# A change to a kernel

A Trainium2 kernel in raw Bass. Each change is traced through the code before it is run; then its result is given, and at the end why.

## The inputs

From the reference program:

~~~python
kernel_name = 'mk_adj_preln_d2_adj_r2_e70964'
_drawn_inputs = setup_inputs
def setup_inputs(seed: int=0):
    np.random.seed(seed)
    _w = jnp.asarray
    def _rec_inputs():
        import jax
        import jax.numpy as jnp
        _gk = jax.random.key(seed)
        x = -0.0005207 + 1.001 * jax.random.normal(jax.random.fold_in(_gk, 1), (4096, 128), jnp.float32)
        _a = jax.random.bernoulli(jax.random.fold_in(_gk, 2), 0.00195312, (4096, 4096))
        _a = jnp.logical_or(_a, jnp.swapaxes(_a, -1, -2))
        _a = jnp.logical_or(_a, jnp.eye(4096, dtype=bool))
        _af = _a.astype(jnp.float32)
        _af = _af * jax.random.uniform(jax.random.fold_in(_gk, 3), (4096, 4096), jnp.float32, 0.05, 2.05)
        adj = _af
        return (x, adj)
    x, adj = _rec_inputs()
    def _L0_gnn_setup():
        import jax, jax.numpy as jnp
        import numpy as np
        N = 4096
        D = 128
        CUTOFF = 1.0
        MU = 1.0
        SIGMA = 0.5
        def sensitivity(r, mu, sigma):
            return jnp.exp(-(1.0 / r - 1.0 / mu) ** 2 / (2.0 * sigma * sigma))
        key = jax.random.key(seed)
        k_z, k_d, k_w = jax.random.split(key, 3)
        z = jax.random.normal(k_z, (N, D), dtype=jnp.float32)
        dist_matrix = jax.random.uniform(k_d, (N, N), dtype=jnp.float32) * 2.0 + 0.05
        W = jax.random.normal(k_w, (D, D), dtype=jnp.float32)
        B = jnp.zeros((D,), dtype=jnp.float32)
        return {'z': z, 'dist_matrix': dist_matrix, 'W': W, 'B': B}
    _L0_gnn_all = _L0_gnn_setup()
    _L0_gnn_in = {k: v for k, v in _L0_gnn_all.items() if k in ('W', 'B')}
    del _L0_gnn_all
    def _L1_gnn_setup():
        import jax, jax.numpy as jnp
        import numpy as np
        N = 4096
        D_IN = 128
        D_OUT = 128
        key = jax.random.key(seed)
        k1, k2, k3 = jax.random.split(key, 3)
        x = jax.random.normal(k1, (N, D_IN), dtype=jnp.float32)
        adj = jax.random.uniform(k2, (N, N), dtype=jnp.float32)
        W = jax.random.normal(k3, (D_OUT, D_IN), dtype=jnp.float32) * (1.0 / np.sqrt(D_IN))
        return {'x': x, 'adj': adj, 'W': W}
    _L1_gnn_all = _L1_gnn_setup()
    _L1_gnn_in = {k: v for k, v in _L1_gnn_all.items() if k in ('W',)}
    del _L1_gnn_all
    return {'x': x, 'adj': adj, 'L0_gnn_W': _L0_gnn_in['W'], 'L0_gnn_B': _L0_gnn_in['B'], 'L1_gnn_W': _L1_gnn_in['W']}
def setup_inputs(seed=0):
    import zlib
    import numpy as np
    out = dict(_drawn_inputs(seed))
    spreads = {'L0_gnn_B': (0.0, 0.435)}
    factors = {}
    for name, (base, spread) in spreads.items():
        noise = np.random.default_rng([zlib.crc32(name.encode()), seed]).standard_normal(out[name].shape)
        drawn = base * np.exp(spread * noise) if base else spread * noise
        out[name] = jnp.asarray(drawn.astype(out[name].dtype))
    for name, factor in factors.items():
        out[name] = (out[name] * factor).astype(out[name].dtype)
    return out
~~~

## The kernel

This version passes the check below.

~~~python
from contextlib import ExitStack
import concourse.bass as bass
from concourse import mybir
P = 128
F32 = mybir.dt.float32
ALU = mybir.AluOpType
ACT = mybir.ActivationFunctionType
AX_X = mybir.AxisListType.X
EPS = 1e-5
CUTOFF = 1.0
LN_GUARD = 2.0 ** -30
G = 8
ORDER = [1, 3, 4, 0, 7, 2, 5, 6]
MIX_STEP = [1, 2, 3, 5, 5, 6, 7, None]
PHASES = [(0, 1, 0), (1, 2, 1), (3, 3, 3), (6, 2, 6)]
LATE = {
    0: [],
    1: [],
    3: [(3, 0, 1, True, False, 0), (7, 0, 2, False, True, 0)],
    6: [(0, 0, 3, True, False, 0), (1, 0, 4, False, True, 0), (2, 1, 3, True, False, 0), (3, 1, 4, False, True, 0),
        (4, 2, 3, True, False, 0), (4, 2, 4, False, True, 0), (5, 0, 5, True, True, 1), (6, 1, 5, True, True, 0),
        (7, 2, 5, True, True, 1)],
}
SHARE = {3: 1, 6: 3}
END_FIRST = (0, 0)
ADDS = {
    0: [],
    1: [(6, "once", None)],
    3: [(7, "once", None), (G, 0, 0)],
    6: [(2, 0, 0), (4, 1, 0), (5, 2, 0), (6, 0, 1), (7, 1, 0), (G, "once", None), (G, 2, 1)],
}
LATE_SLOTS = 3
RAW, KEPT, WTS = 4, 4, 4
AHEAD = 3
X_PARTS = 4
MUL_LAG = 3
def messages(p):
    return {0: [], G - 1: [G - 2, G - 1]}.get(p, [p - 1])
def stored(known, slot=None):
    return [int(c >= known and slot in (None, p % KEPT)) for p, c in enumerate(ORDER)]
def at_once(known):
    return [int(c < known) for c in ORDER]
def per_step(items, known):
    return [sum(min(i[0], G - 1) == p for i in items[known]) for p in range(G)]
def late_slot(known, j):
    return (j - len(LATE[known])) % LATE_SLOTS
def slot_loads(known, slot):
    return [sum(min(job[0], G - 1) == p and late_slot(known, j) == slot for j, job in enumerate(LATE[known]))
            for p in range(G)]
class Turn:
    def __init__(self, first, w, known):
        self.first, self.w, self.known = first, w, known
        self.row = first + w
    def blocks(self, p, per=1):
        return (self.first * G + p) * per + self.w * (G * per)
    def tally(self, events, p=0):
        before = sum(sum(events(k)) * n for f, n, k in PHASES if f < self.first)
        return before + self.w * sum(events(self.known)) + sum(events(self.known)[:p])
def build(nc, x, adj, w0, b0, w1, out):
    N, D = x.shape
    ROWS = N // G
    T = ROWS // P
    NT = N // P
    NB = G * G
    ctx = ExitStack()
    with ctx:
        def sb(name, shape):
            return ctx.enter_context(nc.sbuf_tensor(name, shape, F32))
        def ps(name, shape):
            return ctx.enter_context(nc.psum_tensor(name, shape, F32))
        def sem(name):
            return ctx.enter_context(nc.semaphore(name))
        spill = nc.dram_tensor("adj_t_spill", [G, G + 1, P, T, ROWS], F32, kind="Internal").ap()
        ident = sb("ident", [P, P])
        ones_row = sb("ones_row", [1, P])
        w0_sb = sb("w0_sb", [D, D])
        w1_sb = sb("w1_sb", [D, D])
        w1t = sb("w1t", [D, D])
        b_row = sb("b_row", [1, D])
        b_all = sb("b_all", [P, D])
        x1 = sb("x1", [P, NT, D])
        msg = sb("msg", [P, NT, D])
        support = sb("support", [P, NT, D])
        mixed = sb("mixed", [D, G, ROWS])
        raw = sb("raw", [P, RAW, T, ROWS])
        kept = sb("kept", [P, KEPT, T, ROWS])
        late = sb("late", [P, LATE_SLOTS, T, ROWS])
        wt = sb("wt", [P, WTS, T, ROWS])
        x1t = sb("x1t", [D, ROWS])
        x1_now = sb("x1_now", [P, T, D])
        hid = sb("hid", [P, T, D])
        hid_t = sb("hid_t", [D, ROWS])
        bn = sb("bn", [P, NT, 6])
        mv = sb("mv", [P, NT, 2])
        var0 = sb("var0", [P, NT])
        rs0 = sb("rs0", [P, NT])
        tmp0 = sb("tmp0", [P, NT])
        rowpart = sb("rowpart", [P, T, G])
        pows = sb("pows", [P, 2, T])
        inv = sb("inv", [P, 2, T])
        tmp1 = sb("tmp1", [P, 2, T])
        scale = sb("scale", [P, T])
        dinv = sb("dinv", [P, NT])
        mix_end = sb("mix_end", [D, 2, ROWS])
        fin = sb("fin", [P, 2, T, D])
        turned_ps = ps("turned_ps", [P, T, ROWS])
        acc0 = ps("acc0", [D, ROWS])
        acc_once = ps("acc_once", [D, ROWS])
        acc_late = ps("acc_late", [D, ROWS])
        side = ps("side", [P, ROWS])
        msg_banks = (acc_once, side)
        h0_t = (hid_t, x1t)
        x_loaded = [sem(f"x_loaded{i}") for i in range(X_PARTS)]
        w_loaded = sem("w_loaded")
        raw_loaded = [sem(f"raw_loaded{i}") for i in range(RAW)]
        spilled = [sem(f"spilled{i}") for i in range(KEPT)]
        late_loaded = [sem(f"late_loaded{i}") for i in range(LATE_SLOTS)]
        out_written = [sem(f"out_written{i}") for i in range(2)]
        ident_zeroed = sem("ident_zeroed")
        ident_done = sem("ident_done")
        turned = sem("turned")
        copied = sem("copied")
        summed = sem("summed")
        cut_done = sem("cut_done")
        ln_done = sem("ln_done")
        inv_done = sem("inv_done")
        quad_done = sem("quad_done")
        wt_done = sem("wt_done")
        acc0_done = sem("acc0_done")
        once_done = sem("once_done")
        late_done = sem("late_done")
        added = sem("added")
        x1_kept = sem("x1_kept")
        rows_summed = sem("rows_summed")
        x1t_copied = sem("x1t_copied")
        x1_turned = sem("x1_turned")
        x1_done = sem("x1_done")
        stats_done = sem("stats_done")
        moments_done = sem("moments_done")
        pows_done = sem("pows_done")
        pows_ln = sem("pows_ln")
        pows_exp = sem("pows_exp")
        newton = sem("newton")
        dinv_done = sem("dinv_done")
        scale_done = sem("scale_done")
        hid_done = sem("hid_done")
        hid_turned = sem("hid_turned")
        hid_t_done = sem("hid_t_done")
        sup_multiplied = sem("sup_multiplied")
        sup_done = sem("sup_done")
        small_mm = sem("small_mm")
        small_copied = sem("small_copied")
        bn_all = sem("bn_all")
        mv_all = sem("mv_all")
        var_all = sem("var_all")
        ln_all = sem("ln_all")
        exp_all = sem("exp_all")
        newton_all = sem("newton_all")
        h0_done = sem("h0_done")
        h0_turned = sem("h0_turned")
        h0_t_done = sem("h0_t_done")
        m_multiplied = sem("m_multiplied")
        msg_done = sem("msg_done")
        end_mixed = sem("end_mixed")
        end_added = sem("end_added")
        mix_turned = sem("mix_turned")
        out_summed = sem("out_summed")
        out_relu = sem("out_relu")
        out_done = sem("out_done")
        adj_blocks = adj.rearrange("(g a p) (c j) -> g c p a j", a=T, p=P, j=ROWS)
        x_rows = x.rearrange("(t p) d -> p t d", p=P)
        out_rows = out.rearrange("(g a p) d -> g p a d", a=T, p=P)
        NUM_ADDS = sum(n * len(ADDS[k]) for _, n, k in PHASES)
        NUM_LATE = sum(n * len(LATE[k]) for _, n, k in PHASES)
        LAST_KNOWN = PHASES[-1][2]
        END = [END_FIRST] + [(r, c) for rows in (range(T), range(T, G)) for c in range(LAST_KNOWN, G) for r in rows]
        def turns(eng, turn, phases):
            for first, n, known in phases:
                if n == 1:
                    turn(Turn(first, 0, known))
                else:
                    with eng.Fori(0, n) as w:
                        turn(Turn(first, w, known))
        block = ctx.enter_context(nc.Block())
        @block.sync
        def _(sp):
            def load(t, p, n):
                if n >= RAW:
                    sp.wait_ge(cut_done, t.blocks(p - RAW + 1))
                sp.dma_start(raw[:, p % RAW], adj_blocks[t.row + p // G, ORDER[p % G]]).then_inc(raw_loaded[p % RAW], 16)
            def store(t, p):
                sp.wait_ge(copied, t.blocks(p + 1, 2))
                sp.dma_start(spill[t.row, 1 + ORDER[p]], kept[:, p % KEPT]).then_inc(spilled[p % KEPT], 16)
            def turn(t, last=False):
                for p in range(G):
                    if not (last and p + AHEAD >= G):
                        load(t, p + AHEAD, t.first * G + p + AHEAD)
                    if stored(t.known)[p]:
                        store(t, p)
            sp.dma_start(w0_sb[:], w0).then_inc(w_loaded, 16)
            sp.dma_start(w1_sb[:], w1).then_inc(w_loaded, 16)
            sp.dma_start(b_row[:], b0.rearrange("(a d) -> a d", a=1)).then_inc(w_loaded, 16)
            first = Turn(0, 0, 0)
            load(first, 0, 0)
            for i in range(X_PARTS):
                part = slice(i * NT // X_PARTS, (i + 1) * NT // X_PARTS)
                sp.dma_start(x1[:, part], x_rows[:, part]).then_inc(x_loaded[i], 16)
            for n in range(1, AHEAD):
                load(first, n, n)
            turns(sp, turn, PHASES[:-1])
            f, n, known = PHASES[-1]
            turn(Turn(f, 0, known))
            turn(Turn(f, 1, known), last=True)
            for r in range(G):
                sp.wait_ge(out_done, r + 1)
                sp.dma_start(out_rows[r], fin[:, r % 2]).then_inc(out_written[r % 2], 16)
            for b in range(2):
                sp.wait_ge(out_written[b], 16 * (G // 2))
        @block.gpsimd
        def _(pool):
            nc.gpsimd.memset(ident[:], 0.0).then_inc(ident_zeroed, 1)
            nc.gpsimd.memset(ones_row[:], 1.0).then_inc(x1_kept, 1)
            pool.wait_ge(ident_zeroed, 1)
            nc.gpsimd.affine_select(out=ident[:], in_=ident[:], compare_op=ALU.not_equal, fill=1.0, base=0,
                                    pattern=[[-1, P]], channel_multiplier=1).then_inc(ident_done, 1)
            nc.gpsimd.memset(mixed[:, 0:G // 2], 0.0).then_inc(once_done, 1)
            nc.gpsimd.memset(mixed[:, G // 2:G - 1], 0.0).then_inc(late_done, LATE_SLOTS)
            nc.gpsimd.memset(mixed[:, G - 1:G], 0.0).then_inc(added, 1)
            pool.wait_ge(h0_done, 1)
            for p in range(1, G):
                for a in range(ORDER[p] * T, ORDER[p] * T + T):
                    last = nc.gpsimd.tensor_scalar(support[:, a, :], x1[:, a, :], mv[:, a, 0:1], 0.0,
                                                   ALU.subtract, ALU.max)
                last.then_inc(h0_done, 1)
            def keep_x1(g):
                pool.wait_ge(x1_done, g + 1)
                nc.gpsimd.tensor_copy(x1[:, bass.ds(g * T, T), :], x1_now[:]).then_inc(x1_kept, 1)
            def load_late(t, j):
                _, r, c, _, _, _ = LATE[t.known][j]
                slot = late_slot(t.known, j)
                pool.wait_ge(late_done, t.tally(lambda k: per_step(LATE, k)) + 1 + (j if j >= LATE_SLOTS else slot))
                pool.dma_start(late[:, slot], spill[t.w * SHARE[t.known] + r, 1 + c]).then_inc(late_loaded[slot], 16)
            def wait_spilled(first):
                for slot in range(KEPT):
                    pool.wait_ge(spilled[slot], 16 * sum(n * sum(stored(k, slot)) for f, n, k in PHASES if f < first))
            def turn(t):
                for j, job in enumerate(LATE[t.known]):
                    if job[0] <= 5:
                        load_late(t, j)
                if t.first >= 1:
                    keep_x1(t.row - 1)
                for j, job in enumerate(LATE[t.known]):
                    if job[0] > 5:
                        load_late(t, j)
                if LATE[t.known]:
                    wait_spilled(t.first)
            for phase in PHASES:
                if LATE[phase[2]]:
                    wait_spilled(SHARE[phase[2]])
                turns(pool, turn, [phase])
            wait_spilled(G)
            for j, (r, c) in enumerate(END):
                if j == LATE_SLOTS:
                    keep_x1(G - 1)
                pool.wait_ge(late_done, NUM_LATE + j + 1)
                slot = j % LATE_SLOTS
                pool.dma_start(late[:, slot], spill[r, 1 + c]).then_inc(late_loaded[slot], 16)
        @block.tensor
        def _(pe):
            def turn_tile(t, p, q):
                n = t.first * G + p
                if q == 0:
                    pe.wait_ge(raw_loaded[p % RAW], (n // RAW + 1) * 16 + t.w * (16 * G // RAW))
                if q % 2 == 0 and n >= 1:
                    pe.wait_ge(copied, t.blocks(p - 1, 2) + q // 2 + 1)
                for a in range(T):
                    last = nc.tensor.transpose(turned_ps[:, q, a * P:(a + 1) * P],
                                               raw[:, p % RAW, a, q * P:(q + 1) * P], ident[:])
                if q % 2 == 1:
                    last.then_inc(turned, 1)
            def multiply_weights(t, p, tiles):
                c = ORDER[p % G]
                for q in tiles:
                    if q == 0:
                        pe.wait_ge(wt_done, t.blocks(p + 1))
                        if p == 0 and t.first >= 1:
                            pe.wait_ge(x1t_copied, t.row)
                    mm = nc.tensor.matmul(acc0[:], msg[:, c * T + q, :], wt[:, p % WTS, q, :],
                                          start=(p % G == 0 and q == 0), stop=(p % G == G - 1 and q == T - 1))
                    if q == T - 1:
                        mm.then_inc(acc0_done, 1)
            def mix_once(t, p):
                c, known = ORDER[p], at_once(t.known)
                begins, ends = sum(known[:p]) == 0, sum(known[p + 1:]) == 0
                pe.wait_ge(copied, t.blocks(p + 1, 2))
                if begins:
                    pe.wait_ge(added, t.tally(lambda k: per_step(ADDS, k)) + 1)
                if c == t.known - 1:
                    pe.wait_ge(sup_done, t.known)
                for q in range(T):
                    mm = nc.tensor.matmul(acc_once[:], support[:, c * T + q, :], kept[:, p % KEPT, q, :],
                                          start=(begins and q == 0), stop=(ends and q == T - 1))
                mm.then_inc(once_done, 1)
            def mix_late(t, j):
                _, r, c, begins, ends, bank = LATE[t.known][j]
                slot = late_slot(t.known, j)
                nth = t.tally(lambda k: slot_loads(k, slot)) + j // LATE_SLOTS + 1
                pe.wait_ge(late_loaded[slot], nth * 16)
                if c == t.known - 1:
                    pe.wait_ge(sup_done, t.known)
                if bank == 1:
                    pe.wait_ge(sup_done, t.row)
                if begins:
                    own = [i for i, a in enumerate(ADDS[t.known]) if a[2] == bank]
                    sums = [i for i, job in enumerate(LATE[t.known]) if job[3] and job[5] == bank]
                    k = sums.index(j)
                    pe.wait_ge(added, t.tally(lambda k: per_step(ADDS, k)) + 1 + (own[k - 1] + 1 if k else 0))
                acc = (acc_late, side)[bank]
                for q in range(T):
                    mm = nc.tensor.matmul(acc[:], support[:, c * T + q, :], late[:, slot, q, :],
                                          start=(begins and q == 0), stop=(ends and q == T - 1))
                mm.then_inc(late_done, 1)
            def turn_x1(g):
                pe.wait_ge(x1t_copied, g + 1)
                for a in range(T):
                    last = nc.tensor.transpose(side[:, a * P:(a + 1) * P], x1t[:, a * P:(a + 1) * P], ident[:])
                last.then_inc(x1_turned, 1)
            def turn_hid(g):
                pe.wait_ge(hid_done, g + 1)
                for a in range(T):
                    last = nc.tensor.transpose(side[:, a * P:(a + 1) * P], hid[:, a, :], ident[:])
                last.then_inc(hid_turned, 1)
            def multiply_support(g):
                pe.wait_ge(hid_t_done, g + 1)
                for a in range(T):
                    mm = nc.tensor.matmul(side[:, a * P:(a + 1) * P], hid_t[:, a * P:(a + 1) * P], w1t[:],
                                          start=True, stop=True)
                mm.then_inc(sup_multiplied, 1)
            def turn(t):
                for p in range(G):
                    n = t.first * G + p
                    for q in range(T):
                        turn_tile(t, p, q)
                    if t.first == 0:
                        for m in messages(p):
                            turn_h0(m)
                        if n >= MUL_LAG:
                            multiply_weights(t, p - MUL_LAG, range(T))
                        for m in messages(p):
                            multiply_msg(m)
                    if t.first >= 1 and p == 5:
                        multiply_support(t.row - 1)
                    once = [b for b in range(G) if at_once(t.known)[b] and MIX_STEP[b] == p]
                    jobs = [j for j, job in enumerate(LATE[t.known]) if job[0] == p]
                    first = [] if p in (4, 5) else jobs[:1]
                    if once and p != 5:
                        mix_once(t, once[0])
                    for j in first:
                        mix_late(t, j)
                    if t.first >= 1 and p == 3:
                        turn_x1(t.row - 1)
                    if t.first >= 1:
                        multiply_weights(t, p - MUL_LAG, range(T))
                    if t.first >= 1 and p == 4:
                        turn_hid(t.row - 1)
                    if once and p == 5:
                        mix_once(t, once[0])
                    for j in jobs[len(first):]:
                        mix_late(t, j)
            pe.wait_ge(ident_done, 1)
            pe.wait_ge(x1_kept, 1)
            pe.wait_ge(w_loaded, 48)
            nc.tensor.matmul(acc_once[:, 0:D], ones_row[:], b_row[:], start=True, stop=True)
            nc.tensor.transpose(acc_late[:, 0:D], w1_sb[:], ident[:]).then_inc(small_mm, 1)
            pe.wait_ge(small_copied, 1)
            def turn_h0(m):
                c = ORDER[m]
                pe.wait_ge(h0_done, m + 1)
                if m >= 2:
                    pe.wait_ge(msg_done, m - 1)
                for a in range(T):
                    last = nc.tensor.transpose(msg_banks[m % 2][:, a * P:(a + 1) * P], support[:, c * T + a, :],
                                               ident[:])
                last.then_inc(h0_turned, 1)
            def multiply_msg(m):
                pe.wait_ge(h0_t_done, m + 1)
                for a in range(T):
                    last = nc.tensor.matmul(msg_banks[m % 2][:, a * P:(a + 1) * P],
                                            h0_t[m % 2][:, a * P:(a + 1) * P], w0_sb[:], start=True, stop=True)
                last.then_inc(m_multiplied, 1)
            turns(pe, turn, PHASES)
            def mix_end_block(j):
                r, c = END[j]
                slot = j % LATE_SLOTS
                before = sum(n * sum(slot_loads(k, slot)) for _, n, k in PHASES)
                pe.wait_ge(late_loaded[slot], (before + j // LATE_SLOTS + 1) * 16)
                if j == 0:
                    pe.wait_ge(copied, 2 * NB)
                if r >= T and (r, c) in begins:
                    pe.wait_ge(end_added, r - T + 1)
                for q in range(T):
                    mm = nc.tensor.matmul(turned_ps[:, r % T, :], support[:, c * T + q, :],
                                          late[:, slot, q, :],
                                          start=((r, c) in begins and q == 0), stop=(c == G - 1 and q == T - 1))
                mm.then_inc(late_done, 1)
            def turn_out(r):
                pe.wait_ge(end_added, r + 1)
                if r >= 2:
                    pe.wait_ge(out_summed, r - 1)
                bank = (acc_once, acc_late)[r % 2]
                for a in range(T):
                    last = nc.tensor.transpose(bank[:, a * P:(a + 1) * P], mix_end[:, r % 2, a * P:(a + 1) * P],
                                               ident[:])
                last.then_inc(mix_turned, 1)
            begins = [END_FIRST] + [(r, LAST_KNOWN) for r in range(G) if r != END_FIRST[0]]
            end = Turn(G, 0, G)
            for p in range(MUL_LAG):
                multiply_weights(end, p - MUL_LAG, range(T))
            outs = 0
            for j, (r, c) in enumerate(END):
                if j == T + 1:
                    pe.wait_ge(sup_done, G)
                mix_end_block(j)
                if j == 0:
                    turn_x1(G - 1)
                if j == 1:
                    turn_hid(G - 1)
                if j == 2:
                    multiply_support(G - 1)
                if j >= T + 2 and outs < G and END[j - 1][1] == G - 1:
                    turn_out(END[j - 1][0])
                    outs += 1
            turn_out(G - 1)
        @block.scalar
        def _(act):
            def copy_half(t, p, half):
                n = t.first * G + p
                act.wait_ge(turned, t.blocks(p, 2) + half + 1)
                if half == 0 and n >= KEPT:
                    act.wait_ge(cut_done, t.blocks(p - KEPT + 1))
                    done = max(p - KEPT + 1, 0)
                    if t.known:
                        act.wait_ge(once_done, t.tally(at_once, done) + 1)
                    slot = p % KEPT
                    act.wait_ge(spilled[slot], t.tally(lambda k: stored(k, slot), done) * 16)
                q = half * 2
                nc.scalar.copy(kept[:, p % KEPT, q:q + 2, :], turned_ps[:, q:q + 2, :]).then_inc(copied, 1)
            def log(t, p):
                v = wt[:, p % WTS]
                act.wait_ge(cut_done, t.blocks(p + 1))
                nc.scalar.activation(v, v, ACT.Ln, bias=LN_GUARD).then_inc(ln_done, 1)
            def invert(t, p):
                v = wt[:, p % WTS]
                act.wait_ge(ln_done, t.blocks(p + 1))
                nc.scalar.activation(v, v, ACT.Exp, scale=-1.0).then_inc(inv_done, 1)
            def weigh(t, p):
                v = wt[:, p % WTS]
                act.wait_ge(quad_done, t.blocks(p + 1))
                nc.scalar.activation(v, v, ACT.Exp, scale=-2.0, bias=-2.0).then_inc(wt_done, 1)
            def copy_hid(g):
                act.wait_ge(hid_turned, g + 1)
                nc.scalar.copy(hid_t[:], side[:]).then_inc(hid_t_done, 1)
            def log_pows(g):
                act.wait_ge(pows_done, g + 1)
                nc.scalar.activation(inv[:], pows[:], ACT.Ln).then_inc(pows_ln, 1)
            def exp_pows(g):
                act.wait_ge(pows_ln, g + 1)
                nc.scalar.activation(inv[:], inv[:], ACT.Exp, scale=-0.5).then_inc(pows_exp, 1)
            def std_rows():
                act.wait_ge(var_all, 1)
                nc.scalar.activation(rs0[:], var0[:], ACT.Ln).then_inc(ln_all, 1)
                act.wait_ge(ln_all, 1)
                nc.scalar.activation(rs0[:], rs0[:], ACT.Exp, scale=-0.5).then_inc(exp_all, 1)
            def copy_h0(m):
                act.wait_ge(h0_turned, m + 1)
                if m >= 2:
                    act.wait_ge(m_multiplied, m - 1)
                nc.scalar.copy(h0_t[m % 2][:], msg_banks[m % 2][:]).then_inc(h0_t_done, 1)
            def turn(t):
                for p in range(G):
                    n = t.first * G + p
                    copy_half(t, p, 0)
                    copy_half(t, p, 1)
                    if n >= 1:
                        log(t, p - 1)
                    if n == 1:
                        invert(t, p - 1)
                    if t.first == 0:
                        for m in messages(p):
                            copy_h0(m)
                    if t.first >= 1 and p == 4:
                        log_pows(t.row - 1)
                    if n >= 2:
                        weigh(t, p - 2)
                    if t.first >= 1 and p == 4:
                        copy_hid(t.row - 1)
                        exp_pows(t.row - 1)
                    if n == 1:
                        std_rows()
                    elif n > 1:
                        invert(t, p - 1)
            nc.scalar.preload_act_table_set("natural_log_exp_and_others")
            act.wait_ge(small_mm, 1)
            nc.scalar.copy(w1t[:], acc_late[:, 0:D])
            nc.scalar.copy(b_all[:], acc_once[:, 0:D]).then_inc(small_copied, 1)
            turns(act, turn, PHASES)
            end = Turn(G, 0, G)
            log(end, -1)
            weigh(end, -2)
            invert(end, -1)
            weigh(end, -1)
            log_pows(G - 1)
            copy_hid(G - 1)
            exp_pows(G - 1)
        @block.vector
        def _(dve):
            def row_sum(t, p):
                n = t.first * G + p
                dve.wait_ge(raw_loaded[p % RAW], (n // RAW + 1) * 16 + t.w * (16 * G // RAW))
                if p == 0 and t.first >= 1:
                    dve.wait_ge(rows_summed, t.row)
                nc.vector.tensor_reduce(rowpart[:, :, p:p + 1], raw[:, p % RAW], AX_X, ALU.add).then_inc(summed, 1)
                if p == G - 1:
                    dve.wait_ge(summed, t.blocks(p + 1))
                    if t.first >= 1:
                        dve.wait_ge(pows_ln, t.row)
                    nc.vector.tensor_reduce(pows[:, 0, :], rowpart[:], AX_X, ALU.add).then_inc(rows_summed, 1)
            def cut(t, p):
                v = kept[:, p % KEPT]
                dve.wait_ge(copied, t.blocks(p + 1, 2))
                if t.first * G + p >= WTS:
                    dve.wait_ge(acc0_done, t.blocks(p - WTS + 1))
                nc.vector.scalar_tensor_tensor(out=wt[:, p % WTS], in0=v, scalar=CUTOFF, in1=v, op0=ALU.is_lt,
                                               op1=ALU.mult).then_inc(cut_done, 1)
            def quad(t, p):
                v = wt[:, p % WTS]
                dve.wait_ge(inv_done, t.blocks(p + 1))
                nc.vector.scalar_tensor_tensor(out=v, in0=v, scalar=-2.0, in1=v, op0=ALU.add,
                                               op1=ALU.mult).then_inc(quad_done, 1)
            def add_sum(t, i):
                _, r, bank = ADDS[t.known][i]
                if r == "once":
                    dve.wait_ge(once_done, t.tally(at_once, G) + 1)
                    acc, row = acc_once, t.row
                else:
                    nth = sum(a[1] != "once" for a in ADDS[t.known][:i])
                    j = [j for j, job in enumerate(LATE[t.known]) if job[4]][nth]
                    dve.wait_ge(late_done, t.tally(lambda k: per_step(LATE, k)) + LATE_SLOTS + j + 1)
                    acc, row = (acc_late, side)[bank], t.w * SHARE[t.known] + r
                dve.wait_ge(added, t.tally(lambda k: per_step(ADDS, k)) + i + 1)
                rows = mixed[:, bass.ds(row, 1), :] if not isinstance(row, int) else mixed[:, row:row + 1, :]
                nc.vector.tensor_tensor(rows, acc[:].rearrange("d (a i) -> d a i", a=1), rows,
                                        ALU.add).then_inc(added, 1)
            def copy_x1t(g):
                dve.wait_ge(acc0_done, (g + 1) * G)
                nc.vector.tensor_copy(x1t[:], acc0[:]).then_inc(x1t_copied, 1)
            def make_x1(g):
                dve.wait_ge(x1_turned, g + 1)
                dve.wait_ge(x1_kept, g + 1)
                rows = x1[:, bass.ds(g * T, T), :]
                nc.vector.tensor_tensor(x1_now[:], side[:].rearrange("p (a d) -> p a d", a=T), rows,
                                        ALU.add).then_inc(x1_done, 1)
                dve.wait_ge(x1_done, g + 1)
                for a in range(T):
                    last = nc.vector.bn_stats(bn[:, a, :], x1_now[:, a, :])
                last.then_inc(stats_done, 1)
            def make_hid(g):
                dve.wait_ge(rows_summed, g + 1)
                dve.wait_ge(stats_done, g + 1)
                nc.vector.tensor_scalar(pows[:, 0, :], pows[:, 0, :], 1.0, None, ALU.add)
                for a in range(T):
                    last = nc.vector.bn_aggr(mv[:, a, :], bn[:, a, :])
                last.then_inc(moments_done, 1)
                dve.wait_ge(moments_done, g + 1)
                for a in range(T):
                    last = nc.vector.tensor_scalar(hid[:, a, :], x1_now[:, a, :], mv[:, a, 0:1], 0.0,
                                                   ALU.subtract, ALU.max)
                last.then_inc(hid_done, 1)
                nc.vector.tensor_scalar(pows[:, 1, :], mv[:, 0:T, 1], EPS, None, ALU.add).then_inc(pows_done, 1)
            def newton_step(y, a, tmp, done, before):
                nc.vector.tensor_tensor(tmp, y, y, ALU.mult).then_inc(done, 1)
                dve.wait_ge(done, before + 1)
                nc.vector.scalar_tensor_tensor(out=tmp, in0=tmp, scalar=-0.5, in1=a, op0=ALU.mult,
                                               op1=ALU.mult).then_inc(done, 1)
                dve.wait_ge(done, before + 2)
                nc.vector.scalar_tensor_tensor(out=y, in0=tmp, scalar=1.5, in1=y, op0=ALU.add,
                                               op1=ALU.mult).then_inc(done, 1)
                dve.wait_ge(done, before + 3)
            def make_support(g):
                dve.wait_ge(pows_exp, g + 1)
                newton_step(inv[:], pows[:], tmp1[:], newton, g * 3)
                nc.vector.tensor_copy(dinv[:, bass.ds(g * T, T)], inv[:, 0, :]).then_inc(dinv_done, 1)
                nc.vector.tensor_tensor(scale[:], inv[:, 0, :], inv[:, 1, :], ALU.mult).then_inc(scale_done, 1)
                dve.wait_ge(scale_done, g + 1)
                dve.wait_ge(sup_multiplied, g + 1)
                for a in range(T):
                    last = nc.vector.tensor_scalar(support[:, bass.ds(g * T + a, 1), :], side[:, a * P:(a + 1) * P],
                                                   scale[:, a:a + 1], None, ALU.mult)
                last.then_inc(sup_done, 1)
            def take_moments(i):
                dve.wait_ge(x_loaded[i], 16)
                for a in range(i * NT // X_PARTS, (i + 1) * NT // X_PARTS):
                    last = nc.vector.bn_stats(bn[:, a, :], x1[:, a, :])
                if i < X_PARTS - 1:
                    return
                last.then_inc(bn_all, 1)
                dve.wait_ge(bn_all, 1)
                for a in range(NT):
                    last = nc.vector.bn_aggr(mv[:, a, :], bn[:, a, :])
                last.then_inc(mv_all, 1)
                dve.wait_ge(mv_all, 1)
                for a in range(ORDER[0] * T, ORDER[0] * T + T):
                    last = nc.vector.tensor_scalar(support[:, a, :], x1[:, a, :], mv[:, a, 0:1], 0.0,
                                                   ALU.subtract, ALU.max)
                last.then_inc(h0_done, 1)
                nc.vector.tensor_scalar(var0[:], mv[:, :, 1], EPS, None, ALU.add).then_inc(var_all, 1)
            def make_msg(p):
                dve.wait_ge(m_multiplied, p + 1)
                for a in range(T):
                    n = ORDER[p] * T + a
                    last = nc.vector.scalar_tensor_tensor(out=msg[:, n, :], in0=msg_banks[p % 2][:, a * P:(a + 1) * P],
                                                          scalar=rs0[:, n:n + 1], in1=b_all[:], op0=ALU.mult,
                                                          op1=ALU.add)
                last.then_inc(msg_done, 1)
            def turn(t):
                for p in range(G):
                    n = t.first * G + p
                    if n >= 2:
                        quad(t, p - 2)
                    for i, a in enumerate(ADDS[t.known]):
                        if a[0] == p:
                            add_sum(t, i)
                    row_sum(t, p)
                    if t.first >= 1 and p == 2:
                        copy_x1t(t.row - 1)
                    if n == 0:
                        take_moments(0)
                    if t.first >= 1 and p == 3:
                        make_x1(t.row - 1)
                    cut(t, p)
                    if t.first >= 1 and p == 3:
                        make_hid(t.row - 1)
                    if t.first >= 1 and p == 4:
                        make_support(t.row - 1)
                    if n == 0:
                        for i in range(1, X_PARTS):
                            take_moments(i)
                    if n == 1:
                        dve.wait_ge(exp_all, 1)
                        newton_step(rs0[:], var0[:], tmp0[:], newton_all, 0)
                        dve.wait_ge(small_copied, 1)
                    if t.first == 0:
                        for m in messages(p):
                            make_msg(m)
                for i, a in enumerate(ADDS[t.known]):
                    if a[0] == G:
                        add_sum(t, i)
            turns(dve, turn, PHASES)
            end = Turn(G, 0, G)
            quad(end, -2)
            quad(end, -1)
            copy_x1t(G - 1)
            make_x1(G - 1)
            make_hid(G - 1)
            make_support(G - 1)
            def add_end(r):
                dve.wait_ge(late_done, NUM_LATE + LATE_SLOTS + 1 + END.index((r, G - 1)))
                dve.wait_ge(added, NUM_ADDS + 1)
                if r >= 2:
                    dve.wait_ge(mix_turned, r - 1)
                nc.vector.tensor_tensor(mix_end[:, r % 2, :], turned_ps[:, r % T, :], mixed[:, r, :],
                                        ALU.add).then_inc(end_added, 1)
            def finish(r):
                dve.wait_ge(mix_turned, r + 1)
                if r == 0:
                    dve.wait_ge(x1_kept, G + 1)
                    dve.wait_ge(sup_done, G)
                    dve.wait_ge(dinv_done, G)
                if r >= 2:
                    dve.wait_ge(out_written[r % 2], 16 * (r // 2))
                rows = slice(r * T, r * T + T)
                bank = (acc_once, acc_late)[r % 2]
                nc.vector.tensor_tensor(fin[:, r % 2], bank[:].rearrange("p (a d) -> p a d", a=T),
                                        support[:, rows, :], ALU.add).then_inc(out_summed, 1)
                dve.wait_ge(out_summed, r + 1)
                for a in range(T):
                    last = nc.vector.tensor_scalar(fin[:, r % 2, a, :], fin[:, r % 2, a, :],
                                                   dinv[:, r * T + a:r * T + a + 1], 0.0, ALU.mult, ALU.max)
                last.then_inc(out_relu, 1)
                dve.wait_ge(out_relu, r + 1)
                nc.vector.tensor_tensor(fin[:, r % 2], fin[:, r % 2], x1[:, rows, :], ALU.add).then_inc(out_done, 1)
            for r in range(G):
                add_end(r)
                if r >= 1:
                    finish(r - 1)
            finish(G - 1)
_INS = ["x", "adj", "L0_gnn_W", "L0_gnn_B", "L1_gnn_W"]
def kernel(**inputs):
    import numpy as _np
    import concourse.bacc as _bacc
    from concourse import mybir as _mybir
    from concourse.bass_utils import run_bass_kernel_spmd as _run
    nc = _bacc.Bacc("TRN2", target_bir_lowering=False, num_devices=1)
    arrays, args = {}, []
    for name in _INS:
        a = _np.ascontiguousarray(inputs[name])
        arrays[f"in_{name}_dram"] = a
        args.append(nc.dram_tensor(f"in_{name}_dram", a.shape, _mybir.dt.from_np(a.dtype), kind="ExternalInput").ap())
    shape = inputs["x"].shape
    args.append(nc.dram_tensor("out_0_dram", shape, _mybir.dt.float32, kind="ExternalOutput").ap())
    build(nc, *args)
    r = _run(nc, [arrays], core_ids=[0])
    return r.results[0]["out_0_dram"]
~~~

## The check

Each version is built for the chip and then run in the instruction-level simulator with its race detector on. The run must end, and the outputs must be finite and agree with the reference within bounds. A version can fail by a data race, a semaphore race, a deadlock, NaN or inf, wrong values, a read of memory that it has not written, or a refusal by the build. The simulator fills memory that was never written with NaN and refuses most reads of bytes that still belong to an earlier tile.

## Change 1, to the kernel above

~~~diff
--- before.py
+++ after.py
@@ -33,6 +33,7 @@
 RAW, KEPT, WTS = 4, 4, 4
 AHEAD = 3
 X_PARTS = 4
+POOL_TILES = 1
 MUL_LAG = 3
 def messages(p):
     return {0: [], G - 1: [G - 2, G - 1]}.get(p, [p - 1])
@@ -95,19 +96,20 @@
         var0 = sb("var0", [P, NT])
         rs0 = sb("rs0", [P, NT])
         tmp0 = sb("tmp0", [P, NT])
-        rowpart = sb("rowpart", [P, T, G])
+        rowpart = sb("rowpart", [P, T - POOL_TILES, G])
+        row_acc = sb("row_acc", [P, POOL_TILES, ROWS])
         pows = sb("pows", [P, 2, T])
         inv = sb("inv", [P, 2, T])
         tmp1 = sb("tmp1", [P, 2, T])
         scale = sb("scale", [P, T])
         dinv = sb("dinv", [P, NT])
-        mix_end = sb("mix_end", [D, 2, ROWS])
-        fin = sb("fin", [P, 2, T, D])
         turned_ps = ps("turned_ps", [P, T, ROWS])
         acc0 = ps("acc0", [D, ROWS])
         acc_once = ps("acc_once", [D, ROWS])
         acc_late = ps("acc_late", [D, ROWS])
         side = ps("side", [P, ROWS])
+        mix_end = wt[0:D, 0, 0:2, :]
+        fin = wt[:, 1, 0:2, :].rearrange("p r (a d) -> p r a d", d=D)
         msg_banks = (acc_once, side)
         h0_t = (hid_t, x1t)
         x_loaded = [sem(f"x_loaded{i}") for i in range(X_PARTS)]
@@ -119,7 +121,8 @@
         ident_zeroed = sem("ident_zeroed")
         ident_done = sem("ident_done")
         turned = sem("turned")
-        copied = sem("copied")
+        copied = [sem(f"copied{i}") for i in range(2)]
+        pool_summed = sem("pool_summed")
         summed = sem("summed")
         cut_done = sem("cut_done")
         ln_done = sem("ln_done")
@@ -189,7 +192,7 @@
                     sp.wait_ge(cut_done, t.blocks(p - RAW + 1))
                 sp.dma_start(raw[:, p % RAW], adj_blocks[t.row + p // G, ORDER[p % G]]).then_inc(raw_loaded[p % RAW], 16)
             def store(t, p):
-                sp.wait_ge(copied, t.blocks(p + 1, 2))
+                sp.wait_ge(cut_done, t.blocks(p + 1))
                 sp.dma_start(spill[t.row, 1 + ORDER[p]], kept[:, p % KEPT]).then_inc(spilled[p % KEPT], 16)
             def turn(t, last=False):
                 for p in range(G):
@@ -226,8 +229,19 @@
             nc.gpsimd.memset(mixed[:, 0:G // 2], 0.0).then_inc(once_done, 1)
             nc.gpsimd.memset(mixed[:, G // 2:G - 1], 0.0).then_inc(late_done, LATE_SLOTS)
             nc.gpsimd.memset(mixed[:, G - 1:G], 0.0).then_inc(added, 1)
-            pool.wait_ge(h0_done, 1)
-            for p in range(1, G):
+            def row_sum(t, p):
+                n = t.first * G + p
+                pool.wait_ge(raw_loaded[p % RAW], (n // RAW + 1) * 16 + t.w * (16 * G // RAW))
+                if p == 0 and t.first >= 1:
+                    pool.wait_ge(rows_summed, t.row)
+                part = raw[:, p % RAW, 0:POOL_TILES]
+                if p == 0:
+                    nc.gpsimd.tensor_tensor(row_acc[:], part, part, ALU.max).then_inc(pool_summed, 1)
+                else:
+                    pool.wait_ge(pool_summed, t.blocks(p))
+                    nc.gpsimd.tensor_tensor(row_acc[:], row_acc[:], part, ALU.add).then_inc(pool_summed, 1)
+            def make_h0(p):
+                pool.wait_ge(h0_done, 1)
                 for a in range(ORDER[p] * T, ORDER[p] * T + T):
                     last = nc.gpsimd.tensor_scalar(support[:, a, :], x1[:, a, :], mv[:, a, 0:1], 0.0,
                                                    ALU.subtract, ALU.max)
@@ -244,14 +258,15 @@
                 for slot in range(KEPT):
                     pool.wait_ge(spilled[slot], 16 * sum(n * sum(stored(k, slot)) for f, n, k in PHASES if f < first))
             def turn(t):
-                for j, job in enumerate(LATE[t.known]):
-                    if job[0] <= 5:
-                        load_late(t, j)
-                if t.first >= 1:
-                    keep_x1(t.row - 1)
-                for j, job in enumerate(LATE[t.known]):
-                    if job[0] > 5:
-                        load_late(t, j)
+                loads = list(range(len(LATE[t.known])))
+                for p in range(G):
+                    while loads and LATE[t.known][loads[0]][0] <= p + 2:
+                        load_late(t, loads.pop(0))
+                    row_sum(t, p)
+                    if t.first >= 1 and p == 4:
+                        keep_x1(t.row - 1)
+                    if t.first == 0 and p + 1 < G:
+                        make_h0(p + 1)
                 if LATE[t.known]:
                     wait_spilled(t.first)
             for phase in PHASES:
@@ -272,7 +287,7 @@
                 if q == 0:
                     pe.wait_ge(raw_loaded[p % RAW], (n // RAW + 1) * 16 + t.w * (16 * G // RAW))
                 if q % 2 == 0 and n >= 1:
-                    pe.wait_ge(copied, t.blocks(p - 1, 2) + q // 2 + 1)
+                    pe.wait_ge(copied[q // 2], t.blocks(p))
                 for a in range(T):
                     last = nc.tensor.transpose(turned_ps[:, q, a * P:(a + 1) * P],
                                                raw[:, p % RAW, a, q * P:(q + 1) * P], ident[:])
@@ -292,7 +307,8 @@
             def mix_once(t, p):
                 c, known = ORDER[p], at_once(t.known)
                 begins, ends = sum(known[:p]) == 0, sum(known[p + 1:]) == 0
-                pe.wait_ge(copied, t.blocks(p + 1, 2))
+                for half in range(2):
+                    pe.wait_ge(copied[half], t.blocks(p + 1))
                 if begins:
                     pe.wait_ge(added, t.tally(lambda k: per_step(ADDS, k)) + 1)
                 if c == t.known - 1:
@@ -395,7 +411,8 @@
                 before = sum(n * sum(slot_loads(k, slot)) for _, n, k in PHASES)
                 pe.wait_ge(late_loaded[slot], (before + j // LATE_SLOTS + 1) * 16)
                 if j == 0:
-                    pe.wait_ge(copied, 2 * NB)
+                    for half in range(2):
+                        pe.wait_ge(copied[half], NB)
                 if r >= T and (r, c) in begins:
                     pe.wait_ge(end_added, r - T + 1)
                 for q in range(T):
@@ -433,18 +450,17 @@
             turn_out(G - 1)
         @block.scalar
         def _(act):
-            def copy_half(t, p, half):
+            def copy_half(t, p):
                 n = t.first * G + p
-                act.wait_ge(turned, t.blocks(p, 2) + half + 1)
-                if half == 0 and n >= KEPT:
+                act.wait_ge(turned, t.blocks(p, 2) + 1)
+                if n >= KEPT:
                     act.wait_ge(cut_done, t.blocks(p - KEPT + 1))
                     done = max(p - KEPT + 1, 0)
                     if t.known:
                         act.wait_ge(once_done, t.tally(at_once, done) + 1)
                     slot = p % KEPT
                     act.wait_ge(spilled[slot], t.tally(lambda k: stored(k, slot), done) * 16)
-                q = half * 2
-                nc.scalar.copy(kept[:, p % KEPT, q:q + 2, :], turned_ps[:, q:q + 2, :]).then_inc(copied, 1)
+                nc.scalar.copy(kept[:, p % KEPT, 0:T // 2, :], turned_ps[:, 0:T // 2, :]).then_inc(copied[0], 1)
             def log(t, p):
                 v = wt[:, p % WTS]
                 act.wait_ge(cut_done, t.blocks(p + 1))
@@ -479,8 +495,7 @@
             def turn(t):
                 for p in range(G):
                     n = t.first * G + p
-                    copy_half(t, p, 0)
-                    copy_half(t, p, 1)
+                    copy_half(t, p)
                     if n >= 1:
                         log(t, p - 1)
                     if n == 1:
@@ -490,11 +505,10 @@
                             copy_h0(m)
                     if t.first >= 1 and p == 4:
                         log_pows(t.row - 1)
+                        copy_hid(t.row - 1)
+                        exp_pows(t.row - 1)
                     if n >= 2:
                         weigh(t, p - 2)
-                    if t.first >= 1 and p == 4:
-                        copy_hid(t.row - 1)
-                        exp_pows(t.row - 1)
                     if n == 1:
                         std_rows()
                     elif n > 1:
@@ -519,15 +533,24 @@
                 dve.wait_ge(raw_loaded[p % RAW], (n // RAW + 1) * 16 + t.w * (16 * G // RAW))
                 if p == 0 and t.first >= 1:
                     dve.wait_ge(rows_summed, t.row)
-                nc.vector.tensor_reduce(rowpart[:, :, p:p + 1], raw[:, p % RAW], AX_X, ALU.add).then_inc(summed, 1)
+                nc.vector.tensor_reduce(rowpart[:, :, p:p + 1], raw[:, p % RAW, POOL_TILES:T], AX_X,
+                                        ALU.add).then_inc(summed, 1)
                 if p == G - 1:
                     dve.wait_ge(summed, t.blocks(p + 1))
+                    dve.wait_ge(pool_summed, t.blocks(p + 1))
                     if t.first >= 1:
                         dve.wait_ge(pows_ln, t.row)
-                    nc.vector.tensor_reduce(pows[:, 0, :], rowpart[:], AX_X, ALU.add).then_inc(rows_summed, 1)
+                    nc.vector.tensor_reduce(pows[:, 0, 0:POOL_TILES], row_acc[:], AX_X, ALU.add)
+                    nc.vector.tensor_reduce(pows[:, 0, POOL_TILES:T], rowpart[:], AX_X,
+                                            ALU.add).then_inc(rows_summed, 1)
+            def copy_half(t, p):
+                dve.wait_ge(turned, t.blocks(p + 1, 2))
+                dve.wait_ge(copied[0], t.blocks(p + 1))
+                nc.vector.tensor_copy(kept[:, p % KEPT, T // 2:T, :], turned_ps[:, T // 2:T, :]).then_inc(copied[1], 1)
             def cut(t, p):
                 v = kept[:, p % KEPT]
-                dve.wait_ge(copied, t.blocks(p + 1, 2))
+                dve.wait_ge(copied[1], t.blocks(p + 1))
+                dve.wait_ge(pool_summed, t.blocks(p + 1))
                 if t.first * G + p >= WTS:
                     dve.wait_ge(acc0_done, t.blocks(p - WTS + 1))
                 nc.vector.scalar_tensor_tensor(out=wt[:, p % WTS], in0=v, scalar=CUTOFF, in1=v, op0=ALU.is_lt,
@@ -633,6 +656,7 @@
                     row_sum(t, p)
                     if t.first >= 1 and p == 2:
                         copy_x1t(t.row - 1)
+                    copy_half(t, p)
                     if n == 0:
                         take_moments(0)
                     if t.first >= 1 and p == 3:
~~~

### Trace

1. The hunks in order.
- `POOL_TILES = 1` is added.
- `rowpart` becomes [P, 3, G]; `row_acc` [P, 1, 512] is new.
- `mix_end` and `fin` become views of `wt` slots 0 and 1.
- `copied` splits into two semaphores; `pool_summed` is new.
- The spill store waits on `cut_done`.
- The GpSimd program gains `row_sum`, and `make_h0`, `load_late` and `keep_x1` are interleaved with it.
- The PE waits on `copied` are split by half.
- ScalarE copies banks 0-1 of `turned_ps`; VectorE copies banks 2-3.
- On ScalarE, `copy_hid` and `exp_pows` move before `weigh`.
- VectorE `row_sum` covers tiles 1-3, with two final reductions, and `cut` also waits on `pool_summed`.

2. Space and views. `mix_end` and `fin` took 4096 bytes per partition each and are gone; `row_acc` adds 2048, so the total shrinks. `wt[0:D, 0, 0:2, :]` is [128, 2, 512]. `wt[:, 1, 0:2, :]` splits 512 as 4 x 128 into [P, 2, 4, 128], as the uses of `fin` index it. `wt` is allocated before both.

3. Does anything still use `wt` slots 0 and 1 when `add_end(0)` writes? Row 7 uses slot 0 for block 60 and slot 1 for block 61. Their last readers are the weight matmuls, the final ones issued by `multiply_weights(end, ...)`. VectorE has already run `copy_x1t(G - 1)`, which waits for `acc0_done` at 64. Those matmuls waited on `wt_done`, so the ScalarE writes are behind them too. Reuse inside the tail keeps `mix_turned` at r - 1 for `mix_end` and `out_written` for `fin`. This closes.

4. PSUM handover, block n. PE transposes q = 0,1 and increments `turned` to 2n+1, then q = 2,3 to 2n+2. ScalarE waits for 2n+1 and reads banks 0-1. VectorE waits for 2n+2 and reads banks 2-3. Block n+1 writes bank 0 only after `copied[0]` is at least n+1 and bank 2 only after `copied[1]` is at least n+1. `turned_ps` has one 2 KiB bank per q, so the two readers never share a bank. At the end PE waits for 64 on both before `mix_end_block(0)`.

5. Who protects `kept` against the new VectorE write? ScalarE waits on `cut_done`, `once_done` and `spilled` for block n-4 before its half. VectorE has no such waits, but `dve.wait_ge(copied[0], t.blocks(p + 1))` stands before its copy, and `copied[0]` is incremented only after ScalarE passed those waits. At n = 4 that means cut 0 done and store 0 landed. `cut` then waits for `copied[1]` at n+1, which covers the same-engine read after write that the Trainium skill's VectorE page says needs a semaphore. The store waits for `cut_done`, behind both halves.

6. Can a load overwrite `raw` while GpSimd reads it? The load of block n+4 waits for `cut_done` n+1. `cut(n)` waits for `pool_summed` n+1, so GpSimd has finished block n, and its `raw_loaded` wait has passed before the slot semaphore grows again. PE is covered through `turned`.

7. `row_acc`. At p = 0, max of `part` with itself is a copy. For p = 1..7 GpSimd waits for `pool_summed` at n, which closes the accumulation chain. At p = 7 VectorE waits for 8(row+1) and reduces [P, 1, 512] into `pows[:, 0, 0:1]`, shape [P, 1]; `rowpart` [P, 3, 8] gives `pows[:, 0, 1:4]`. Rewriting `row_acc` at the next p = 0 waits for `rows_summed` at `t.row`. The first reduction has no increment, but the second follows it on VectorE's strict FIFO and carries `rows_summed`. Both `tensor_tensor` operands are in SBUF, legal for GpSimd. The sum is only regrouped.

8. Row 0 on GpSimd: `row_sum(0)`, then `make_h0(1)` waits for `h0_done` 1. VectorE runs `take_moments(0)`, then `cut(0)`, which needs `pool_summed` 1, already issued. It goes on to `take_moments(3)`, giving `h0_done` 1. PE at step p needs `h0_done` p for message p-1; `make_h0(p-1)` follows `row_sum(p-2)`. Step 7 needs 8, and `make_h0(7)` follows `row_sum(6)`. No cycle.

9. Can a late load now stall GpSimd before a `row_sum` that PE needs? Take known = 6. At p = 0 jobs 0-2 wait at most for the previous turn's job 8, at PE step 7, and all previous row sums are issued. At p = 1 job 3 needs job 0 mixed, PE step 0. At p = 2 job 4 needs job 1 (step 1) and job 5 needs job 2 (step 2). Job 2 waits for ADDS index 0, at the head of VectorE step 2; reaching it needs `cut(1)`, hence `row_sum(1)`, already issued. `quad(0)` needs ScalarE's step 1 and `cut(0)` only.

10. Continuing: at p = 3 job 6 needs job 3, in PE step 3 before `turn_x1`; its tiles need `copied[1]` for block 2, from VectorE step 2. That copy follows `copy_x1t`, which needs the weight product of block 7 of the previous row, in PE step 2, with its `weigh` in ScalarE step 1. At p = 4 job 7 needs job 4, which comes after `turn_hid` and needs ADDS index 1 at the head of VectorE step 4. `make_hid` and that add need `cut(3)`, thus `row_sum(3)`, issued before. At p = 5 job 8 needs job 5, PE step 4. Known = 3 has two jobs with looser thresholds.

11. Moved instructions. `copy_hid` at ScalarE step 4 waits for PE `turn_hid`, which follows the product of block 1, whose `weigh` was in ScalarE step 3; it does not need `weigh(2)`. `make_support` at VectorE step 4 waits for PE step 5, which needs `copied[1]` of block 4, copied earlier in that step, and `copy_hid`. `keep_x1` at p = 4 waits for `x1_done` from VectorE step 3, and `make_x1` of the next row waits for `x1_kept`. `wait_spilled` at turn end still orders spill reads in later turns; the stores it awaits belong to earlier rows, whose row sums are issued.

12. `mix_once` always mixes a block below the current step (0 at 1, 3 at 5, 6 at 7), and both split waits name that block plus one. In the tail, `cut(63)` needs `pool_summed` 64, issued before `wait_spilled(G)`, so the tail does not start short.

13. No fault is found. The riskiest new access is VectorE's write of the upper half of `kept` with no direct wait on store or mix; `dve.wait_ge(copied[0], t.blocks(p + 1))` closes it. The next is the GpSimd read of `raw`, closed by `dve.wait_ge(pool_summed, t.blocks(p + 1))` in `cut`. The forecast is a pass.

Verdict before the run: it passes the check (chance of passing: 88 in 100).

### Result

The version was refused by the build.

~~~text
AssertionError: tensor_tensor on nc.gpsimd: max with in0 dt.float32, in1 dt.float32 and out dt.float32 has no Pool-engine datapath: with a floating-point out the Pool engine runs only pow, or add, subtract and mult on floating-point inputs (neuron-cc: NCC_IBIR766 "the Pool engine only supports pow/add/subtract/mult for float TensorTensor", or NCC_IXCG966 / NCC_IXCG083 when in0 is a 32- or 64-bit integer); use nc.vector.tensor_tensor
  line 275, in _: turns(pool, turn, [phase])
  line 183, in turns: turn(Turn(first, 0, known))
  line 265, in turn: row_sum(t, p)
  line 239, in row_sum: nc.gpsimd.tensor_tensor(row_acc[:], part, part, ALU.max).then_inc(pool_summed, 1)
~~~

## Trying a fix

The message refuses `tensor_tensor` on `nc.gpsimd` with `max`, where `in0`, `in1` and `out` are all `dt.float32`: for a floating-point output the Pool engine runs only pow, add, subtract and mult. Its line 239 is the `p == 0` branch of GpSimd's `row_sum`, `nc.gpsimd.tensor_tensor(row_acc[:], part, part, ALU.max)`, which change 1 adds. The calls at lines 183, 265 and 275 reach it in the first turn, so the build stops at the first block of row 0. The maximum of `part` with itself only copies tile 0 into `row_acc`, to start the row's sum. A repair can supply that start in a form Pool runs, keeping the `pool_summed` increment. `nc.gpsimd.tensor_copy` is already used so in `keep_x1`. The `p > 0` branch uses `ALU.add`, which the message allows. `make_h0` has `ALU.max` in a `tensor_scalar`, unchanged from the passing kernel. No other printed place has the slip.

~~~diff
--- before.py
+++ after.py
@@ -237,5 +237,5 @@
                 part = raw[:, p % RAW, 0:POOL_TILES]
                 if p == 0:
-                    nc.gpsimd.tensor_tensor(row_acc[:], part, part, ALU.max).then_inc(pool_summed, 1)
+                    nc.gpsimd.tensor_copy(row_acc[:], part).then_inc(pool_summed, 1)
                 else:
                     pool.wait_ge(pool_summed, t.blocks(p))
~~~

The copy has one float32 input and an output of the same shape, [128, 1, 512], and leaves the same bytes in `row_acc`. `pool_summed` still grows by one per block, so every wait on it keeps its count, and no space is added. The remaining risk is a second fault that the refusal hid: the interleaved GpSimd order, the `wt` views or the split `copied`. Recounting those orders shows no cycle and no unordered access, so a pass is likely. Chance of passing: 89 in 100.

The patched version passed the check.

The run confirms that GpSimd's `tensor_copy` is accepted and that the whole change with it passes the check; the patched version was not run on a chip. The patch cures the fault: the copy does what the refused line meant to do, and every `pool_summed` count stays. It adds no wait and gives up no overlap and no part of the change. No other place needs mending. The hunks were run together, so none is proven alone.

## Why change 1 failed

The rule comes from the build's message: an elementwise `tensor_tensor` on the Pool engine must name an operation that Pool runs for the dtypes of its operands, and having the operands in SBUF is not enough. Before the change GpSimd issued no `tensor_tensor` at all. The row sums were VectorE's `tensor_reduce` over all `T` tiles, so nothing in the kernel depended on that rule.

On a chip. The build refuses this version, so no program exists and nothing reaches a chip.

The trace in hindsight. Step 7 went wrong. It said "Both `tensor_tensor` operands are in SBUF, legal for GpSimd", which tests the memory only; the ALU operation and the dtype were assumed legal. The line shows the operation, and the helper `sb` makes `raw` and `row_acc` `F32`, so knowing Pool's list of float operations would have settled it. The `ALU.max` on GpSimd in the kernel that passes stands in `tensor_scalar`, a different instruction, and vouches for nothing here.

Step 13's "No fault is found" and its forecast of a pass are therefore false for this version; it ranked only ordering risks. The handover arguments of steps 4 to 6 apply unchanged to the patched version, which keeps each wait and count, and its pass agrees with them.

To carry over. When a change adds an instruction on GpSimd, check the triple of instruction, ALU operation and dtype against what Pool accepts, besides the operands' memory: a float32 `tensor_tensor` with max is refused, while add is accepted.
